# A change to a kernel

A Trainium2 kernel in Tile for eight cores. Each change is traced through the code before it is run; then its result is given, and at the end why.

## The inputs

From the reference program:

~~~python
kernel_name = 'mk_flamingo_gated_d1_seqx_r4_c9df8a'
~~~

The reference program's inputs, by name, type and shape, before any split over the cores:

~~~text
x: bfloat16 [16, 128, 1024]
ctx_4096: bfloat16 [16, 128, 1024]
g_xattn: bfloat16 [1]
g_ffn: bfloat16 [1]
L0_xattn_Wq: bfloat16 [1024, 1024]
L0_xattn_bq: bfloat16 [1024]
L0_xattn_Wk: bfloat16 [1024, 1024]
L0_xattn_bk: bfloat16 [1024]
L0_xattn_Wv: bfloat16 [1024, 1024]
L0_xattn_bv: bfloat16 [1024]
L0_xattn_interference: bfloat16 [16, 4, 4]
L0_xattn_amp: bfloat16 [1]
L0_xattn_Wo: bfloat16 [1024, 1024]
L0_xattn_bo: bfloat16 [1024]
L0_ffn_W_org: bfloat16 [1024, 1024]
L0_ffn_lora_down: bfloat16 [8, 1024, 64]
L0_ffn_lora_up: bfloat16 [8, 64, 1024]
L0_ffn_lora_keys: bfloat16 [8, 128]
L0_ffn_Wq: bfloat16 [128, 1024]
~~~

## The kernel

This version passes the check below.

~~~python
import ml_dtypes
import numpy as np
from concourse import bass, mybir
from concourse.libnrt import (
    PhysicalAddress,
    get_dma_mask_from_physical,
    logical_to_physical_core_id,
)
F32 = mybir.dt.float32
BF = mybir.dt.bfloat16
I32 = mybir.dt.int32
ALU = mybir.AluOpType
ACT = mybir.ActivationFunctionType
AX = mybir.AxisListType
GROUPS = [list(range(8))]
def input_shard_spec():
    a = ("core_a", "core_b", "hbm")
    return {"x": (a, None, None), "ctx_4096": (a, None, None)}
def _consts():
    p = np.arange(128)
    h2, d, i = p // 64, (p // 4) % 16, p % 4
    mask = np.zeros((128, 2, 4, 16))
    for r in range(128):
        mask[r, h2[r], :, d[r]] = 1.0
    delta = np.zeros((128, 4))
    delta[p, i] = 1.0
    rows = np.stack([0.25 * ((p // 16) % 2 == 0), 0.25 * ((p // 16) % 2 == 1)], 1)
    mean = np.full((128, 1), 1.0 / 128)
    wide = np.concatenate([np.eye(128), mask.reshape(128, 128), delta, rows, mean], 1)
    sel = np.stack([(h2 == r // 4) & (i == r % 4) for r in range(8)]).astype(float)
    half = np.zeros((8, 256))
    half[0, 0:64] = 1.0
    half[0, 128 + 64:256] = 1.0
    return wide.astype(ml_dtypes.bfloat16), np.concatenate([sel, half], 1).astype(ml_dtypes.bfloat16)
def kernel(tc, ins, outs):
    nc = tc.nc
    V, S, G, T = nc.vector, nc.scalar, nc.gpsimd, nc.tensor
    out = outs[0]
    wide_np, narrow_np = _consts()
    wide_d = nc.inline_tensor(wide_np, name="cst_wide")
    narrow_d = nc.inline_tensor(narrow_np, name="cst_narrow")
    with (
        tc.sbuf_pool(name="w", bufs=1) as wp,
        tc.sbuf_pool(name="act", bufs=1) as ap,
        tc.sbuf_pool(name="rot", bufs=3) as rp,
        tc.psum_pool(name="ps2", bufs=2) as ps2,
        tc.psum_pool(name="ps1", bufs=4) as ps1,
        tc.manual_schedule(engines={mybir.EngineType.PE, mybir.EngineType.SP, mybir.EngineType.DVE,
                                    mybir.EngineType.Pool, mybir.EngineType.Activation}),
    ):
        x_sb = ap.tile([128, 2, 1024], BF, name="x_sb")
        ctxT = ap.tile([128, 8, 256], BF, name="ctxT")
        WT = {n: wp.tile([128, 8, 1024], BF, name=f"wT_{n}") for n in "kqvo"}
        src = {"k": ins["L0_xattn_Wk"], "q": ins["L0_xattn_Wq"], "v": ins["L0_xattn_Wv"],
               "o": ins["L0_xattn_Wo"], "f": ins["L0_ffn_W_org"]}
        down = wp.tile([128, 8, 8, 64], BF, name="down")
        up = wp.tile([128, 4, 1024], BF, name="up")
        wfqT = wp.tile([128, 8, 128], BF, name="wfqT")
        cst = wp.tile([128, 263], BF, name="cst")
        cst2 = wp.tile([8, 384], BF, name="cst2")
        small = wp.tile([32, 128], BF, name="small")
        i8 = wp.tile([8, 8, 4], BF, name="i8")
        gsc = wp.tile([128, 3], BF, name="gsc")
        bo_b = wp.tile([128, 1024], BF, name="bo_b")
        def wload(n, r0, r1):
            nc.sync.dma_start_transpose(out=WT[n][:, :, r0:r1], in_=src[n][r0:r1, :])
        with nc.allow_non_contiguous_dma(reason="small parameter loads"):
            nc.sync.dma_start_transpose(
                out=ctxT[:], in_=ins["ctx_4096"][:, :, :].rearrange("b s d -> (b s) d"))
            wload("k", 0, 128)
            for b in range(2):
                nc.sync.dma_start(out=x_sb[:, b], in_=ins["x"][b])
            S.dma_start(out=cst[:], in_=wide_d[:, :])
            G.dma_start(
                out=i8[:],
                in_=ins["L0_xattn_interference"][:, :, :].rearrange("(c h) i j -> (h i) c j", h=2))
            G.dma_start(out=cst2[:], in_=narrow_d[:, :])
            for j, n in enumerate(("L0_xattn_bk", "L0_xattn_bq", "L0_xattn_bv")):
                (S if j else G).dma_start(out=small[8 * j:8 * j + 8, :], in_=ins[n][:].rearrange("(a b) -> a b", a=8))
            G.dma_start(out=small[24:32, :], in_=ins["L0_ffn_lora_keys"][:, :])
            for j, n in enumerate(("L0_xattn_amp", "g_xattn", "g_ffn")):
                G.dma_start(out=gsc[:, j:j + 1], in_=ins[n][:].unsqueeze(0).to_broadcast([128, 1]))
            wload("k", 128, 256)
            wload("k", 256, 512)
            wload("k", 512, 768)
            wload("k", 768, 896)
            wload("k", 896, 1024)
            for r in range(0, 1024, 256):
                wload("q", r, r + 256)
                wload("v", r, r + 256)
                if r == 0:
                    nc.sync.dma_start(out=bo_b[:], in_=ins["L0_xattn_bo"][:].unsqueeze(0).to_broadcast([128, 1024]))
            for r in range(0, 1024, 512):
                wload("o", r, r + 512)
            nc.sync.dma_start_transpose(out=wfqT[:], in_=ins["L0_ffn_Wq"][:, :])
            for c in range(8):
                nc.sync.dma_start(
                    out=down[:, c], in_=ins["L0_ffn_lora_down"][:, c * 128:(c + 1) * 128, :].rearrange("e p r -> p e r"))
        WT["f"] = wp.tile([128, 8, 1024], BF, name="wT_f", tag="wT_k")
        for r in range(0, 1024, 512):
            wload("f", r, r + 512)
        nc.sync.dma_start(
            out=up[:], in_=ins["L0_ffn_lora_up"][:, :, :].rearrange("e r o -> (e r) o").rearrange("(j p) o -> p j o", p=128))
        ident = cst[:, 0:128]
        mask4 = cst[:, 128:256]
        delta = cst[:, 256:260]
        rows = cst[:, 260:262]
        mean_col = cst[:, 262:263]
        sel = cst2[:, 0:128]
        half0 = cst2[0:1, 128:256]
        half1 = cst2[0:1, 256:384]
        warm = rp.tile([128, 512], BF, name="warm", tag="warm", bufs=1)
        V.memset(warm[:], 0.0)
        wps = ps2.tile([128, 512], F32, name="wps", tag="big")
        for _ in range(12):
            T.matmul(wps[:], lhsT=warm[:, 0:128], rhs=warm[:], start=True, stop=True)
        sc = ap.tile([128, 3], F32, name="sc")
        nhalf = ap.tile([128, 1], F32, name="nhalf")
        V.memset(nhalf[:], -0.5)
        ones = ap.tile([128, 1], BF, name="ones")
        V.memset(ones[:], 1.0)
        V.tensor_scalar(sc[:, 0:1], gsc[:, 0:1], 0.1, None, op0=ALU.mult)
        tgx, tgf = sc[:, 1:2], sc[:, 2:3]
        rowsf = ap.tile([128, 2], F32, name="rowsf")
        V.tensor_copy(rowsf[:], rows)
        S.activation(sc[:, 1:3], gsc[:, 1:3], ACT.Tanh)
        def stats(st, src_ap, h):
            V.bn_stats(st[:, h], src_ap[:, h * 512:(h + 1) * 512])
        def transpose8(src, evacs):
            for k in range(2):
                tp = ps1.tile([128, 4, 128], BF, name="tp", tag="mm")
                for c in range(4):
                    o = (4 * k + c) * 128
                    T.transpose(tp[:, c], src[:, o:o + 128], ident)
                evacs[k](tp[:], slice(4 * k, 4 * k + 4))
        xT = ap.tile([128, 8, 256], BF, name="xT")
        xns, sts, mvs, rss = {}, {}, {}, {}
        def ln_stats(b, src):
            sts[b] = rp.tile([128, 2, 6], F32, name="st", tag="st")
            for h in range(2):
                stats(sts[b], src, h)
        def ln_rstd(b):
            mvs[b] = rp.tile([128, 2], F32, name="mv", tag="mv")
            V.bn_aggr(mvs[b][:], sts[b][:])
            rss[b] = rp.tile([128, 1], F32, name="rstd", tag="rstd")
            V.tensor_scalar(rss[b][:], mvs[b][:, 1:2], 1e-5, None, op0=ALU.add)
            G.tensor_tensor(out=rss[b][:], in0=rss[b][:], in1=nhalf[:], op=ALU.pow)
        def ln_apply(b, src, dst, h):
            hs = slice(h * 512, (h + 1) * 512)
            V.tensor_scalar(dst[:, hs], src[:, hs], mvs[b][:, 0:1], rss[b][:], op0=ALU.subtract, op1=ALU.mult)
        xb = ap.tile([128, 2, 1024], F32, name="xb")
        bos = ap.tile([128, 1024], F32, name="bos", tag="O")
        def residual():
            G.tensor_scalar(bos[:], bo_b[:], tgx, None, op0=ALU.mult)
            for b in range(2):
                G.tensor_tensor(out=xb[:, b], in0=x_sb[:, b], in1=bos[:], op=ALU.add)
        KT = ap.tile([128, 8, 256], BF, name="KT")
        QP = ap.tile([128, 8, 2, 2, 128], BF, name="QP")
        VV = ap.tile([128, 2, 64, 17], BF, name="VV")
        E = ap.tile([128, 8, 4, 2, 2, 128], BF, name="E")
        G.memset(VV[:, :, :, 16:17], 1.0)
        raws = {}
        def bd_of(c):
            return BD[:, c].rearrange("p h j d -> p (h j d)")
        def proj(n, c, rhs):
            ps = ps1.tile([128, 256], F32, name="pr", tag="mm")
            for i in range(8):
                T.matmul(ps[:], lhsT=WT[n][:, i, c * 128:(c + 1) * 128], rhs=rhs[:, i],
                         start=(i == 0), stop=(i == 7))
            return ps
        def biased(n, j, c, ps):
            raw = rp.tile([128, 256], BF, name=f"raw_{n}", tag=f"raw_{n}")
            V.tensor_scalar(raw[:], ps[:], bias[:, 8 * j + c:8 * j + c + 1], None, op0=ALU.add)
            raws[n, c] = raw
        def mix_k(c):
            pk = ps1.tile([128, 256], F32, name="pk", tag="mm")
            T.matmul(pk[:], lhsT=bd_of(c), rhs=raws["k", c][:], start=True, stop=True)
            S.copy(KT[:, c], pk[:])
        def mix_q(c):
            pq = ps1.tile([128, 256], F32, name="pq", tag="mm")
            T.matmul(pq[:], lhsT=bd_of(c), rhs=raws["q", c][:], start=True, stop=True)
            pqv = pq[:].rearrange("p (b t) -> p b t", b=2)
            V.tensor_tensor(out=QP[:, c], in0=pqv.unsqueeze(2).to_broadcast([128, 2, 2, 128]),
                            in1=rowsf[:].unsqueeze(1).unsqueeze(3).to_broadcast([128, 2, 2, 128]), op=ALU.mult)
        def mix_v(c):
            pv = ps1.tile([128, 2, 128], F32, name="pv", tag="mm")
            for b in range(2):
                T.matmul(pv[:, b], lhsT=raws["v", c][:, b * 128:(b + 1) * 128], rhs=bd_of(c), start=True, stop=True)
            S.copy(VV[:, :, 8 * c:8 * c + 8, 0:16], pv[:].rearrange("p b (h d) -> p b h d", h=8))
        def scores(c):
            sps = [ps2.tile([128, 2, 512], F32, name="sp", tag="big") for _ in range(2)]
            for g in range(4):
                for b in range(2):
                    T.matmul(
                        sps[g // 2][:, g % 2, b * 256:(b + 1) * 256],
                        lhsT=KT[32 * g:32 * g + 32, c, b * 128:(b + 1) * 128],
                        rhs=QP[32 * g:32 * g + 32, c, b].rearrange("p a t -> p (a t)"),
                        start=True, stop=True)
            for gp in range(2):
                S.activation(E[:, c, 2 * gp:2 * gp + 2].rearrange("p g b a t -> p (g b a t)"),
                             sps[gp][:].rearrange("p g f -> p (g f)"), ACT.Exp)
        O = ap.tile([128, 2, 1024], BF, name="O")
        OT = ap.tile([128, 8, 2, 128], BF, name="OT")
        rcp = ap.tile([128, 2, 4, 16], F32, name="rcp")
        def attend(p, b):
            po = ps1.tile([128, 16, 17], F32, name="po", tag="mm")
            for hh in range(16):
                c, k = 2 * p + hh // 8, hh % 8
                T.matmul(po[:, hh], lhsT=E[:, c, k // 2, b, k % 2], rhs=VV[:, b, 16 * p + hh],
                         start=True, stop=True)
            V.reciprocal(rcp[:, b, p], po[:, :, 16])
            ov = O[:, b, p * 256:(p + 1) * 256].rearrange("p (h d j) -> p h j d", h=4, d=16)
            V.tensor_tensor(
                out=ov, in0=po[:, :, 0:16].rearrange("p (h j) d -> p h j d", h=4),
                in1=rcp[:, b, p].rearrange("p (h j) -> p h j", h=4).unsqueeze(3).to_broadcast([128, 4, 4, 16]),
                op=ALU.mult)
        def flip(p, b, evac=V.tensor_copy):
            tp = ps1.tile([128, 2, 128], BF, name="tpo", tag="mm")
            for k in range(2):
                o = p * 256 + k * 128
                T.transpose(tp[:, k], O[:, b, o:o + 128], ident)
            evac(OT[:, 2 * p:2 * p + 2, b], tp[:])
        smT_ps = ps1.tile([128, 32], BF, name="smT_ps", tag="mm")
        T.transpose(smT_ps[:], small[:], ident[0:32, 0:32])
        bias = ap.tile([128, 24], F32, name="bias")
        V.tensor_copy(bias[:], smT_ps[:, 0:24])
        keysT = ap.tile([128, 8], BF, name="keysT")
        V.tensor_copy(keysT[:], smT_ps[:, 24:32])
        t_ps = ps1.tile([128, 8, 4], F32, name="t_ps", tag="mm")
        T.matmul(t_ps[:], lhsT=sel, rhs=i8[:], start=True, stop=True)
        tI = ap.tile([128, 8, 4], BF, name="tI")
        V.scalar_tensor_tensor(
            out=tI[:], in0=t_ps[:], scalar=sc[:, 0:1],
            in1=delta.unsqueeze(1).to_broadcast([128, 8, 4]), op0=ALU.mult, op1=ALU.add)
        BD = wp.tile([128, 8, 2, 4, 16], BF, name="BD")
        m4 = mask4.rearrange("p (h j d) -> p h j d", h=2, j=4)
        for h in range(2):
            V.tensor_tensor(
                out=BD[:, :, h], in0=m4[:, h].unsqueeze(1).to_broadcast([128, 8, 4, 16]),
                in1=tI[:].unsqueeze(3).to_broadcast([128, 8, 4, 16]), op=ALU.mult)
        for c in range(7):
            biased("k", 0, c, proj("k", c, ctxT))
            if c >= 1:
                mix_k(c - 1)
            if c < 2:
                ln_stats(c, x_sb[:, c])
                ln_rstd(c)
            if c == 2:
                for b in range(2):
                    xns[b] = rp.tile([128, 1024], BF, name="xn", tag="xn", bufs=2)
                    for h in range(2):
                        ln_apply(b, x_sb[:, b], xns[b], h)
            if c in (4, 5):
                b = c - 4
                transpose8(xns[b], [lambda tp, k, b=b: S.copy(xT[:, k, b * 128:(b + 1) * 128], tp)] * 2)
        residual()
        def values(c):
            biased("v", 2, c, proj("v", c, ctxT))
        for c in range(8):
            biased("q", 1, c, proj("q", c, xT))
            if c < 2:
                mix_k(c + 6)
            if c == 0:
                biased("k", 0, 7, proj("k", 7, ctxT))
            if c >= 1:
                scores(c - 1)
            if c in (4, 6):
                for b in range(2):
                    attend((c - 4) // 2, b)
            if c >= 2:
                mix_v(c - 2)
            if 1 <= c < 7:
                values(c - 1)
            if c in (5, 7):
                for b in range(2):
                    flip((c - 5) // 2, b)
            mix_q(c)
        values(6)
        scores(7)
        x2 = xb
        y = ap.tile([128, 2, 1024], BF, name="y", tag="xT")
        yT = ap.tile([128, 8, 2, 128], BF, name="yT", tag="ctxT")
        HT = ap.tile([128, 2, 4, 128], BF, name="HT")
        pieces = [(0, 0, 512), (0, 512, 1024)] + [(1, o, o + 256) for o in range(0, 768, 256)]
        pieces += [(1, 768, 896), (1, 896, 1024)]
        obs = {(b, lo): ap.tile([128, hi - lo], BF, name=f"ob{b}_{lo}") for b, lo, hi in pieces}
        land = [wp.tile([128, 8, 1024], BF, name=f"land{n}", tag=f"wT_{n}") for n in "qv"]
        every = [land[b][:, 0:7, lo:hi] for b, lo, hi in pieces]
        pas = {}
        def oproj(b, h, lo, hi):
            if lo == 0:
                pas[b, h] = (ps2 if b else ps1).tile([128, 512], F32, name="pa", tag="big" if b else "mm")
            pa, hs = pas[b, h], slice(h * 512, (h + 1) * 512)
            for c in range(lo, hi):
                T.matmul(pa[:], lhsT=OT[:, c, b], rhs=WT["o"][:, c, hs], start=(c == 0), stop=(c == 7))
            if hi == 8:
                V.scalar_tensor_tensor(out=x2[:, b, hs], in0=pa[:], scalar=tgx,
                                       in1=xb[:, b, hs], op0=ALU.mult, op1=ALU.add)
        def ln2(b):
            ln_stats(b, x2[:, b])
            ln_rstd(b)
            for h in range(2):
                ln_apply(b, x2[:, b], y[:, b], h)
        flag = rp.tile([1, 1], I32, name="flag", tag="flag", bufs=1)
        def check():
            mm = rp.tile([128, 3], F32, name="mm", tag="mmx", bufs=1)
            bad = rp.tile([128, 1], BF, name="bad", tag="bad", bufs=1)
            flat = rcp[:].rearrange("p b g h -> p (b g h)")
            V.tensor_reduce(out=mm[:, 0:1], in_=flat, axis=AX.X, op=ALU.max)
            V.tensor_reduce(out=mm[:, 1:2], in_=flat, axis=AX.X, op=ALU.min)
            V.tensor_scalar(mm[:, 2:3], mm[:, 0:1], 1e30, None, op0=ALU.is_gt)
            V.scalar_tensor_tensor(out=bad[:], in0=mm[:, 1:2], scalar=1e-30, in1=mm[:, 2:3],
                                   op0=ALU.is_lt, op1=ALU.add)
            return bad
        def raise_flag(bad):
            pg = ps1.tile([1, 1], F32, name="pg", tag="mm")
            T.matmul(pg[:], lhsT=bad[:], rhs=ones[:], start=True, stop=True)
            S.copy(flag[:], pg[:])
        def attention_with_max():
            sub = wp.tile([128, 8, 128], F32, name="sub", tag="wT_q")
            pr = wp.tile([128, 8, 128], BF, name="probs", tag="wT_v")
            top = rp.tile([128, 8], F32, name="top", tag="top", bufs=1)
            for c in range(8):
                for b in range(2):
                    sp = ps2.tile([128, 8, 128], F32, name="sq", tag="big")
                    for h in range(8):
                        g, a = h // 2, h % 2
                        T.matmul(sp[:, h], lhsT=QP[32 * g:32 * g + 32, c, b, a],
                                 rhs=KT[32 * g:32 * g + 32, c, b * 128:(b + 1) * 128], start=True, stop=True)
                    V.tensor_reduce(out=top[:], in_=sp[:], axis=AX.X, op=ALU.max)
                    V.tensor_tensor(out=sub[:], in0=sp[:], in1=top[:].unsqueeze(2).to_broadcast([128, 8, 128]),
                                    op=ALU.subtract)
                    S.activation(pr[:].rearrange("p h k -> p (h k)"), sub[:].rearrange("p h k -> p (h k)"), ACT.Exp)
                    pt = ps1.tile([128, 4, 2, 128], BF, name="pt", tag="mm")
                    for h in range(8):
                        T.transpose(pt[:, h // 2, h % 2], pr[:, h], ident)
                    V.tensor_copy(E[:, c, :, b], pt[:])
            for b in range(2):
                V.scalar_tensor_tensor(out=xb[:, b], in0=bo_b[:], scalar=tgx, in1=x_sb[:, b],
                                       op0=ALU.mult, op1=ALU.add)
            for p in range(4):
                for b in range(2):
                    attend(p, b)
                    flip(p, b)
            for b in range(2):
                for h in range(2):
                    oproj(b, h, 0, 8)
            ln2(0)
        def ytrans(b):
            transpose8(y[:, b], [lambda tp, k: S.copy(yT[:, k, b], tp)] * 2)
        mTs, qTs, cfs, phs = {}, {}, {}, {}
        def means(b):
            pm = ps1.tile([128, 8], F32, name="pm", tag="mm")
            for c in range(8):
                T.matmul(pm[:, c:c + 1], lhsT=y[:, b, c * 128:(c + 1) * 128], rhs=mean_col, start=True, stop=True)
            mTs[b] = rp.tile([128, 8], BF, name="mT", tag="mT")
            S.copy(mTs[b][:], pm[:])
        def query(b):
            pq = ps1.tile([128, 1], F32, name="pqf", tag="mm")
            for c in range(8):
                T.matmul(pq[:], lhsT=wfqT[:, c], rhs=mTs[b][:, c:c + 1], start=(c == 0), stop=(c == 7))
            qTs[b] = rp.tile([128, 1], BF, name="qT", tag="qT")
            S.copy(qTs[b][:], pq[:])
        def route(b):
            pe = ps1.tile([1, 8], F32, name="pe", tag="mm")
            T.matmul(pe[:], lhsT=qTs[b][:], rhs=keysT[:], start=True, stop=True)
            mx = rp.tile([1, 4], F32, name="mx", tag="mx")
            V.tensor_reduce(out=mx[:, 0:1], in_=pe[:], axis=AX.X, op=ALU.max)
            isk = float(1.0 / np.sqrt(128.0))
            V.tensor_scalar(mx[:, 1:2], mx[:, 0:1], -isk, None, op0=ALU.mult)
            ex = rp.tile([1, 8], F32, name="ex", tag="ex")
            S.activation(ex[:], pe[:], ACT.Exp, bias=mx[:, 1:2], scale=isk, accum_out=mx[:, 2:3])
            V.reciprocal(mx[:, 3:4], mx[:, 2:3])
            cf = rp.tile([1, 8], BF, name="cf", tag="cf")
            V.tensor_scalar(cf[:], ex[:], mx[:, 3:4], None, op0=ALU.mult)
            cfs[b] = cf
        def hidden(b, lo, hi):
            if lo == 0:
                phs[b] = ps1.tile([128, 4, 128], F32, name="ph", tag="mm")
            ph = phs[b]
            for j in range(lo, hi):
                for c in range(8):
                    T.matmul(ph[:, j], lhsT=down[:, c, 2 * j:2 * j + 2].rearrange("p e r -> p (e r)"),
                             rhs=yT[:, c, b], start=(c == 0), stop=(c == 7))
        def mixing(b):
            pc = ps1.tile([128, 4], F32, name="pc", tag="mm")
            cfv = cfs[b][:].rearrange("p (j t) -> p j t", t=2)
            T.matmul(pc[:], lhsT=half0, rhs=cfv[:, :, 0], start=True, stop=False)
            T.matmul(pc[:], lhsT=half1, rhs=cfv[:, :, 1], start=False, stop=True)
            cfb = rp.tile([128, 4], F32, name="cfb", tag="cfb")
            V.tensor_copy(cfb[:], pc[:])
            V.tensor_tensor(out=HT[:, b], in0=phs[b][:], in1=cfb[:].unsqueeze(2).to_broadcast([128, 4, 128]), op=ALU.mult)
        pfs = {}
        def base(b, lo, hi):
            pfs[b, lo] = ps1.tile([128, hi - lo], F32, name="pf", tag="mm") if hi - lo < 512 else \
                ps2.tile([128, 512], F32, name="pf", tag="big")
            for c in range(8):
                T.matmul(pfs[b, lo][:], lhsT=yT[:, c, b], rhs=WT["f"][:, c, lo:hi], start=(c == 0), stop=False)
        def lift(b, lo, hi):
            ps = pfs[b, lo]
            for j in range(4):
                T.matmul(ps[:], lhsT=HT[:, b, j], rhs=up[:, j, lo:hi], start=False, stop=(j == 3))
            V.scalar_tensor_tensor(out=obs[b, lo][:], in0=ps[:], scalar=tgf,
                                   in1=x2[:, b, lo:hi], op0=ALU.mult, op1=ALU.add)
        mix_v(6)
        values(7)
        attend(2, 0)
        attend(2, 1)
        mix_v(7)
        flip(2, 0)
        flip(2, 1)
        oproj(0, 0, 0, 6)
        attend(3, 0)
        oproj(0, 1, 0, 6)
        flip(3, 0, S.copy)
        attend(3, 1)
        oproj(1, 0, 0, 2)
        oproj(0, 0, 6, 8)
        oproj(0, 1, 6, 8)
        bad = check()
        ln2(0)
        oproj(1, 0, 2, 6)
        flip(3, 1, S.copy)
        oproj(1, 1, 0, 6)
        raise_flag(bad)
        oproj(1, 0, 6, 8)
        oproj(1, 1, 6, 8)
        unsafe = nc.values_load(flag[:], engines=[mybir.EngineType.PE, mybir.EngineType.DVE,
                                                  mybir.EngineType.Activation, mybir.EngineType.Pool], min_val=0, max_val=128)
        with tc.If(unsafe, preferred_fallthrough_block=False):
            attention_with_max()
        ln2(1)
        ytrans(0)
        means(0)
        hidden(0, 0, 2)
        query(0)
        hidden(0, 2, 4)
        route(0)
        base(0, 0, 512)
        mixing(0)
        ytrans(1)
        means(1)
        lift(0, 0, 512)
        query(1)
        base(0, 512, 1024)
        route(1)
        lift(0, 512, 1024)
        hidden(1, 0, 4)
        mixing(1)
        for _, lo, hi in pieces[2:]:
            base(1, lo, hi)
            lift(1, lo, hi)
        view = out[:, :, :].rearrange("(r b) p f -> b p r f", b=2)
        with tc.collective(replica_groups=GROUPS, shared_outs=[t[:] for t in land], sems=len(pieces)) as cc:
            for arm in tc.SwitchCoreId([mybir.EngineType.Pool, mybir.EngineType.SP]):
                node, r = arm.node_id_4, arm.logical % 8
                phys = [logical_to_physical_core_id(arm.logical - r + k, node) for k in range(8)]
                mask = [get_dma_mask_from_physical(phys[k], phys[0]) for k in range(8)]
                root = PhysicalAddress.from_phys(phys[0], node_id=node)
                if r == 0:
                    cc.wait_entry_barrier(synchronizes=[t[:] for t in land])
                for i, (b, lo, hi) in enumerate(pieces):
                    if r:
                        cc.remote_dma(every[i][:, r - 1], obs[b, lo][:], remote_sem=cc.sems[i],
                                      pid=root.pnc, routing_id=root.rid, dma_engine_mask=mask[r])
                    else:
                        nc.sync.dma_start(out=view[b, :, 0, lo:hi], in_=obs[b, lo][:])
                        cc.wait_inc(cc.sems[i], sum(m.bit_count() for m in mask[1:]), acquire=[every[i]])
                        nc.sync.dma_start(out=view[b, :, 1:8, lo:hi], in_=every[i])
~~~

## The check

Each version is built for the chip and then run in the instruction-level simulator with its race detector on. The run must end, and the outputs must be finite and agree with the reference within bounds. A version can fail by a data race, a semaphore race, a deadlock, NaN or inf, wrong values, a read of memory that it has not written, or a refusal by the build. The simulator fills memory that was never written with NaN and refuses most reads of bytes that still belong to an earlier tile. Tile gives a tile its slot at its first write; tiles of one tag take their slots in the order in which the code first writes them, while other ready work may be reordered; a deadlock over slots is found when the kernel is built. The race detector takes semaphore waits and drains, with what follows from them, as order. Queue order serves between TensorE's matmuls and transposes, except in the row-tile case below; on another engine it does not order a compute instruction's write after an earlier compute instruction's read, whatever the distance. It also counts as data races, when nothing orders them, two engines on one PSUM bank and 32-partition quadrant, reads included; two matmuls from different row tiles of one tiling mode into one bank and quadrant; and two Pool instructions in which different Q7 cores both read or both write the same 16 partitions, the cores being counted from each operand's start partition. A wait on an engine's compute instruction covers its earlier compute instructions. Most reads of SBUF or PSUM bytes last written under another tensor's name are refused, padding included.

## Change 1, to the kernel above

~~~diff
--- before.py
+++ after.py
@@ -308,7 +308,7 @@
             flat = rcp[:].rearrange("p b g h -> p (b g h)")
             V.tensor_reduce(out=mm[:, 0:1], in_=flat, axis=AX.X, op=ALU.max)
             V.tensor_reduce(out=mm[:, 1:2], in_=flat, axis=AX.X, op=ALU.min)
-            V.tensor_scalar(mm[:, 2:3], mm[:, 0:1], 1e30, None, op0=ALU.is_gt)
+            V.tensor_scalar(mm[:, 2:3], mm[:, 0:1], 1e30, None, op0=ALU.is_le)
             V.scalar_tensor_tensor(out=bad[:], in0=mm[:, 1:2], scalar=1e-30, in1=mm[:, 2:3],
                                    op0=ALU.is_lt, op1=ALU.add)
             return bad
~~~

### Trace

1. The diff has one hunk, in `check()`: the third `V.tensor_scalar` writes `mm[:, 2:3]` from `mm[:, 0:1]` and now uses `ALU.is_le` against 1e30 in place of `ALU.is_gt`. Shapes, tags and engines are unchanged. The value goes to `bad`, then `flag`, then `unsafe`, which steers `tc.If`.

2. Operands: a [128, 1] F32 SBUF input, an immediate and a comparison on the Vector engine. The op has the same form as `is_lt` on the next line. Nothing here would make the build refuse it.

3. Is `rcp` fully written before `check()`? `attend` writes `rcp[:, b, p]` for p 0 and 1 in the loop (c = 4, 6), for p = 2 after it, then `attend(3, 0)` and `attend(3, 1)`. All 2·4·16 = 128 columns are written under their own name.

4. Values by hand. `rcp` is 1/(sum of 128 exps). With moderate scores it is near 1/128, so max <= 1e30 gives `mm[:, 2:3]` = 1. The minimum is not below 1e-30, so `is_lt` gives 0, and `bad` = 0 + 1 = 1 in each partition. Before the change it was 0 + 0.

5. `raise_flag` multiplies `bad` by `ones` over 128 partitions: `pg` = 128.0, exact in F32, and `S.copy` makes it integer 128. Does this break `max_val=128`? No, 128 equals the bound. `unsafe` is non-zero, so every core now runs `attention_with_max()`, which ordinary inputs skipped before.

6. Would that branch compute the right numbers? It subtracts a row maximum before the exp, which cancels in the normalisation. `pr` [query, key] is transposed to [key, query] and goes to `E[:, c, :, b]`, shape [128, 4, 2, 128], matching `pt`. `xb` is rebuilt from `bo_b`, `tgx` and `x_sb` before `oproj` adds to it, so no residual is counted twice. `ln2(0)` recomputes `y` for b = 0. Values look equal within rounding.

7. Space and names in the branch: `sub` is 8·128·4 = 4096 bytes in the 16 KiB slot of `wT_q`, and `probs` is 2048 bytes in `wT_v`. Each is written before it is read. The last `values(7)` and the q projections precede the branch. The build already carried these tiles, so the slot plan does not change.

8. PSUM in the branch. `sp = ps2.tile([128, 8, 128], F32, ...)` holds 4096 bytes, two banks of 2048. Each `sp[:, h]` is 512 bytes, so h = 0..3 lie in the first bank and h = 4..7 in the second. The matmul has `g, a = h // 2, h % 2` and operands `QP[32 * g:32 * g + 32, ...]` and `KT[32 * g:32 * g + 32, ...]`, so K = 32 and the row tile is 32g.

9. First trip, c = 0, b = 0: h = 0, 1 use row tile 0 into the first bank; h = 2, 3 use row tile 32 into that same bank. All write 128 partitions, thus all four quadrants. Is there a wait between h = 1 and h = 2? None is written, and the instructions between are only TensorE matmuls. The Trainium skill's page on PSUM says different row tiles may not access one bank at the same time and that software must synchronise them; measured, such writes raise the collision error at four or more columns. Here there are 128.

10. Does column disjointness close it? No, the rule goes by bank and quadrant. Does queue order? The check excepts row tiles from it. The second bank repeats the pattern: h = 4, 5 on row tile 64 and h = 6, 7 on row tile 96. A middle trip (c = 4) and the last (c = 7, b = 1) are the same.

11. Contrast with `scores`: `sps[g // 2][:, g % 2, ...]` with [128, 2, 512] F32 gives every g a bank of its own, four banks for four row tiles. The common path keeps the rule, and the branch does not.

12. Weighing: the inverted comparison is harmless to the result but sends execution into the fallback. Its first score matmuls put row tiles 0 and 32 into one bank and quadrant with nothing between them, on every schedule, before any output is written. Wrong values are not expected from the arithmetic. The remaining doubt is whether the detector reports this pair inside the branch. The forecast is a data race.

Verdict before the run: it fails with a data race (chance of passing: 12 in 100).

### Result

The version failed with a data race.

~~~text
concourse.bass_interp.WorkerRaceCondition: Worker process crashed during simulation: 1 (exit code 1), 2 (exit code 1), 3 (exit code 1), 4 (exit code 1), 5 (exit code 1), 6 (exit code 1), 7 (exit code 1), 8 (exit code 1)
Worker 1 raised bass_rust.PsumBankConflict: PSUM bank conflict (core 0): PE WRITE(sq_979) and the earlier PE WRITE(sq_979) both use PSUM bank 2, partitions 0-31, and nothing orders them: the earlier instruction is PE instruction #994 and engine PE is only synchronized with PE instructions through #986. PSUM collision: two Tensor Engine matmuls from different row tiles (stationary operands at SBUF partitions 0 and 32, tiling mode 32x128) write the same PSUM bank quadrant (partitions 0-127 and 0-127) without ordering. The PE array runs different row tiles of one tiling mode concurrently; on trn2 [cut]
Prior Instruction I-981 :  PE Matmult out=[dt.float32@sq_979_set+128:[[1024, 128], [1, 128]]] in=[dt.bfloat16@KT_196_set:[[2048, 32], [1, 128]], dt.bfloat16@QP_197_set+128:[[4096, 32], [1, 128]]] start_tensor_calc=True stop_tensor_calc=True tile_size=(32, 128) tile_position=(0, 0) ldweights=False  layer=timed_kernel
Current Instruction I-982 :  PE Matmult out=[dt.float32@sq_979_set+256:[[1024, 128], [1, 128]]] in=[dt.bfloat16@KT_196_set+65536:[[2048, 32], [1, 128]], dt.bfloat16@QP_197_set+131072:[[4096, 32], [1, 128]]] start_tensor_calc=True stop_tensor_calc=True tile_size=(32, 128) tile_position=(32, 0) ldweights=False  layer=timed_kernel
Prior Instruction Traceback:
File "kernel.py", line 431, in kernel
attention_with_max()
File "kernel.py", line 328, in attention_with_max
T.matmul(sp[:, h], lhsT=QP[32 * g:32 * g + 32, c, b, a],
~~~

## Trying a fix

Steps 8 to 10 found this. The message's sq_979 is `sp`: I-981 at tile_position (0, 0) writes at +128, I-982 at (32, 0) at +256, both in bank 2. As in `scores`, each `g` needs its own bank; `is_le` stays. No other printed place repeats it.

~~~diff
--- before.py
+++ after.py
@@ -323,12 +323,16 @@
             for c in range(8):
                 for b in range(2):
-                    sp = ps2.tile([128, 8, 128], F32, name="sq", tag="big")
+                    sqs = [ps2.tile([128, 2, 512], F32, name="sq", tag="big") for _ in range(2)]
                     for h in range(8):
                         g, a = h // 2, h % 2
-                        T.matmul(sp[:, h], lhsT=QP[32 * g:32 * g + 32, c, b, a],
+                        T.matmul(sqs[g // 2][:, g % 2, a * 128:(a + 1) * 128],
+                                 lhsT=QP[32 * g:32 * g + 32, c, b, a],
                                  rhs=KT[32 * g:32 * g + 32, c, b * 128:(b + 1) * 128], start=True, stop=True)
-                    V.tensor_reduce(out=top[:], in_=sp[:], axis=AX.X, op=ALU.max)
-                    V.tensor_tensor(out=sub[:], in0=sp[:], in1=top[:].unsqueeze(2).to_broadcast([128, 8, 128]),
-                                    op=ALU.subtract)
+                    for g in range(4):
+                        sv = sqs[g // 2][:, g % 2, 0:256].rearrange("p (a k) -> p a k", a=2)
+                        tg = top[:, 2 * g:2 * g + 2]
+                        V.tensor_reduce(out=tg, in_=sv, axis=AX.X, op=ALU.max)
+                        V.tensor_tensor(out=sub[:, 2 * g:2 * g + 2], in0=sv,
+                                        in1=tg.unsqueeze(2).to_broadcast([128, 2, 128]), op=ALU.subtract)
                     S.activation(pr[:].rearrange("p h k -> p (h k)"), sub[:].rearrange("p h k -> p (h k)"), ACT.Exp)
                     pt = ps1.tile([128, 4, 2, 128], BF, name="pt", tag="mm")
~~~

Four row tiles now write four banks, and a bank's next use waits for the Vector reads of its tile. Both slots of `big` are held per trip, 4096 bytes each as in `scores`, so the PSUM total is unchanged. Only written columns 0:256 of a bank are read. The remaining risk is that the branch, not executed to its end before, hides a second race or a rounding excess; reading its other lines shows none, so a pass is likely. Chance of passing: 82 in 100.

The patched version passed the check.

The pass confirms that one bank per `g` cures the conflict, and the outputs agree with the reference within the check's bounds on the path that `is_le` selects. The change is kept whole, so the guard stays inverted: if every partition's largest `rcp` is above 1e30 and none is below 1e-30, `unsafe` is 0 and the branch is skipped. A run that takes the branch does not test that case. A trip now holds both `big` slots. The patched version was not run on a chip. No other place needs mending for the row tiles.

## Why change 1 failed

The deciding rule is in the Trainium skill's PSUM page: different row tiles of one tiling mode may not write one PSUM bank and quadrant unless software orders them, and disjoint columns do not help. Before the change `is_gt` skipped the branch on ordinary inputs, and this skip alone protected its lines.

A chip would be harmed: the skill reports error 1004 measured at four or more columns, and here there are 128 (this kernel on a chip: not run).

The trace in hindsight. The forecast was right, and steps 8 and 9 decided it. Step 2 has a slip: "The op has the same form as `is_lt` on the next line". That line is a `scalar_tensor_tensor` with a tensor `in1`, while the changed one is a `tensor_scalar` without; the result does not turn on it. Step 1 calls the changed line "the third `V.tensor_scalar`" of `check()`; it is the third Vector instruction there and the only `V.tensor_scalar`, which changes nothing in the forecast. The failure settles step 12's doubt whether the detector reports the pair inside the branch. Step 6's claim of equal values was not reached in the failing version; the pass of the patched version bears it out within the check's bounds.

To carry over. When a change flips the condition of a rarely taken branch, trace that branch as new code. For matmuls on row tiles of one tiling mode, of 32 or 64 rows, check that each PSUM bank and quadrant gets writes from one row tile only, unless a wait or an explicit drain separates them.
